# A change to a kernel

A Trainium2 kernel in raw Bass. Each change is traced through the code before it is run; then its result is given, and at the end why.

## The inputs

The reference program's inputs, by name, type and shape:

~~~text
x: float32 [8, 1024, 512]
ctx_1024: float32 [8, 1024, 512]
g_xattn: float32 [1]
g_ffn: float32 [1]
L0_xattn_w_q: float32 [512, 512]
L0_xattn_w_k: float32 [512, 512]
L0_xattn_w_v: float32 [512, 512]
L0_ffn_W1: float32 [2048, 512]
L0_ffn_b1: float32 [2048]
L0_ffn_W2: float32 [512, 2048]
L0_ffn_b2: float32 [512]
~~~

## The kernel

This version passes the check below. Parts that the changes do not touch are left out, as marked.

~~~python
from contextlib import ExitStack
import math
import concourse.bass as bass
from concourse import mybir
ALU = mybir.AluOpType
ACT = mybir.ActivationFunctionType
AX = mybir.AxisListType
F32 = mybir.dt.float32
F16 = mybir.dt.float16
I32 = mybir.dt.int32
P = 128
HI, LO = 0, 1
PASSES = ((HI, HI), (LO, HI), (HI, LO))
def gated_block(nc, x, ctxT, g_xattn, g_ffn, wqT, wkT, wv, w1T, b1c, w2T, b2, out):
    B, _, DC, S = ctxT.shape
    N, D = x.shape
    FC = b1c.shape[1]
    NT = N // P
    TB = S // P
    BODY = 2 * TB
    TURNS = NT // BODY
    GT = 4
    NG = NT // GT
    EPS = 1e-5
    NEG = -3.0e38
    XN = 2.0 ** 10
    TOP = 2.0 ** 13
    T_DOWN = 2.0 ** -18
    V_DOWN = 2.0 ** -22
    P_UP = 2.0 ** 14
    G_TOP = 2.0 ** 14
    TINY = 2.0 ** -40
# ... lines 33 to 35 left out
    with es:
        def sb(name, shape, dt=F32):
            return es.enter_context(nc.sbuf_tensor(name, shape, dt))
        def ps(name, shape, dt=F32):
            return es.enter_context(nc.psum_tensor(name, shape, dt))
        def sem(name):
            return es.enter_context(nc.semaphore(name))
# ... lines 43 to 47 left out
        v_s = sb("v_s", [P, 2, 2, TB, D], F16)
        xnT = sb("xnT", [P, 2, 2, DC, 2 * P], F16)
        x_ring = sb("x_ring", [P, 8, D])
        xn32 = sb("xn32", [P, 2, D])
        xn_s = sb("xn_s", [P, 2, 2, D], F16)
        p32 = sb("p32", [P, S])
        p_s = sb("p_s", [P, 2, 2, S], F16)
        pT = sb("pT", [P, 2, 2, TB, P], F16)
        w1_s = sb("w1_s", [P, DC, FC * P], F16)
        w2_s = sb("w2_s", [P, FC, D], F16)
        WR = 3
        WCH = 1024
# ... lines 60 to 62 left out
        b2_row = sb("b2_row", [P, D])
        b1_s = sb("b1_s", [P, FC])
# ... lines 65 to 69 left out
        mv = sb("mv", [P, 2, 2])
        var_s = sb("var_s", [P, 2])
        rstd = sb("rstd", [P, 2])
        minus_half = sb("minus_half", [P, 1])
# ... lines 74 to 77 left out
        osc = sb("osc", [P, 2])
# ... lines 79 to 98 left out
        e_ps = ps("e_ps", [P, S])
        v_ps = ps("v_ps", [P, D])
        t_ps = ps("t_ps", [P, 2, 2 * P])
        o_ps = ps("o_ps", [P, D])
# ... lines 103 to 106 left out
        ctx_in = sem("ctx_in")
        ctx_in0 = [sem(f"ctx_in0_{h}") for h in range(2)]
        w_qk_in = [sem(f"w_qk_in{c}") for c in range(DC)]
        w_v_in, small_in = sem("w_v_in"), sem("small_in")
        consts = sem("consts")
        a_mm, wqk_max, a_bound, a_bound_all = sem("a_mm"), sem("wqk_max"), sem("a_bound"), sem("a_bound_all")
        wmax, w_diag, wmax_all = sem("wmax"), sem("w_diag"), sem("wmax_all")
# ... lines 114 to 116 left out
        tanh_done = sem("tanh_done")
# ... lines 118 to 120 left out
        bn_done, aggr_done, ln_var, ln_rstd = sem("bn_done"), sem("aggr_done"), sem("ln_var"), sem("ln_rstd")
        xn_ready, xn_hi, xn_lo = sem("xn_ready"), sem("xn_hi"), sem("xn_lo")
        x_turned = [sem(f"x_turned{i}") for i in range(2)]
# ... lines 124 to 130 left out
        pv_mm, o_inv, o_scaled, o_done = sem("pv_mm"), sem("o_inv"), sem("o_scaled"), sem("o_done")
# ... lines 132 to 134 left out
        w_negs, w_ternary = sem("w_negs"), sem("w_ternary")
        x2_loaded = [sem(f"x2_loaded{i}") for i in range(8)]
        x2_biased = sem("x2_biased")
        h_mm, g_act, g_hi, g_split = sem("h_mm"), sem("g_act"), sem("g_hi"), sem("g_split")
# ... lines 139 to 142 left out
        def col(c, n=1):
            return sc[:, c:c + n]
        C_ALLW = C_ALLA + 2
        wmx = col(C_ALLW + 2, 2 * DC).rearrange("p (w c) -> p w c", w=2)
        wmp, wbound = col(C_ALLW + 2 + 2 * DC, DC), col(C_ALLW + 2 + 3 * DC)
        MAXES = m_ps[:, 0:2 * P]
        BOUND = m_ps[:, 2 * P:2 * P + 1]
        TOTALS = m_ps[:, 3 * P:3 * P + 2]
        WARM = 10
        ctx_batches = ctxT
        LN_LEAD, XT_LEAD, T_LEAD = 5, 4, 2
        FIRST_SLOT = -LN_LEAD
        W_PLAN = {NT - 15: "SS", NT - 14: "SSS", NT - 13: "SSS", NT - 12: "TSS", NT - 11: "TSS", NT - 10: "TSS",
                  NT - 9: "TSS", NT - 8: "T", NT - 7: "T", NT - 6: "T", NT - 5: "T", NT - 4: "TT", NT - 3: "TT",
                  NT - 2: "TT", NT - 1: "TT"}
        TOTAL_SLOTS = {NT - 13: 0, NT - 9: 1}
        CTX_SPLITS = {5: (0,), 6: (1, 2), 7: (3,)}
        def ctx_step(s):
            return s % TB
        W_CHUNKS = [(src, dst, k) for src, dst in ((w1T, w1_s), (w2T, w2_s)) for k in range(DC * FC * P // WCH)]
        NW = len(W_CHUNKS)
        W_STEPS = []
# ... lines 165 to 167 left out
        def w_turn(t, kind):
            return [(m, n) for m, (at, k, n) in enumerate(W_STEPS) if at == t and k == kind]
        def w_dst(n):
            _, dst, k = W_CHUNKS[n]
            return dst[:, :, :].rearrange("p a n -> p (a n)")[:, k * WCH:(k + 1) * WCH]
        PV0 = 2
        O0 = 1
        def p_turned_by(it, s):
            return it * (BODY // 2) * 32 + (s // 2 + 2) * 32
        def turned_before(it, s):
            return it * BODY * 16 + 16 * ((s + LN_LEAD) - (s + LN_LEAD) % 2)
        LN_STEPS = (1, 3, 6, 9)
        def t_bank(s):
            return t_ps[:, :, :] if s != -1 else o_ps[:, :].rearrange("p (a n) -> p a n", a=2)
        block = es.enter_context(nc.Block())
        @block.sync
        def _(sp):
            def load_x(tile):
                sp.dma_start(x_ring[:, tile], x_tiles[tile]).then_inc(x_in[tile], 16)
            load_x(0)
            for c in range(DC):
                sp.dma_start(wqk_in[:, 0, c], wqT[:, c]).then_inc(w_qk_in[c], 16)
                if c == 0:
                    load_x(1)
            for h in range(2):
                sp.dma_start(raw[:, h * 2 * S:(h + 1) * 2 * S],
                             ctx_batches[0][:, 2 * h:2 * h + 2].rearrange("p c s -> p (c s)")).then_inc(ctx_in0[h], 16)
            for t in range(2, 7):
                load_x(t)
            def load_ctx(batch):
                sp.wait_ge(ctx_split, 4 * batch)
                sp.dma_start(raw[:, :], ctx_batches[batch].rearrange("p c s -> p (c s)")).then_inc(ctx_in, 16)
            def load_weights(m):
                if m >= WR:
                    _, kind, n = W_STEPS[m - WR]
                    sp.wait_ge(w_summed if kind == "S" else w_ternary, n + 1)
                src, _, k = W_CHUNKS[W_STEPS[m][2]]
                sp.dma_start(w_in[:, m % WR], src[:, k * WCH:(k + 1) * WCH]).then_inc(w_loaded[m % WR], 16)
            def load_x2(tile, u):
                sp.dma_start(x2_in[:, u], out_tiles[tile]).then_inc(x2_loaded[u], 16)
            def turn(k, r, dst):
                sp.wait_ge(xn_lo, k + 1)
                sp.sem_inc(turn_issued, 1)
                for a in (HI, LO):
                    sp.dma_start_transpose(dst[:, a], xn_s[:, r, a]).then_inc(x_turned[r], 16)
            def turn_row(it, s, last=False):
                t = it * BODY + s
                k = t + XT_LEAD
                if last and k >= NT:
                    turn(k, s % 2, yT[:, 0, :, :, (k - NT) * P:(k - NT + 1) * P])
                    return
                if s + XT_LEAD >= 4:
                    sp.wait_ge(t_mm, k - 2)
                    sp.sem_inc(turn_free, 1)
                pr, q = ((s + XT_LEAD) // 2) % 2, (s + XT_LEAD) % 2
                turn(k, s % 2, xnT[:, pr, :, :, q * P:(q + 1) * P])
            def turn_p(it, s):
                r, w = s % 2, s % TB + 1
                sp.wait_ge(p_split, it * BODY + s + 1)
                sp.sem_inc(p_turn_issued, 1)
                sp.wait_ge(pv_mm, it * BODY + s - 1 + PV0)
                sp.sem_inc(p_turn_issued, 1)
                for a in (HI, LO):
                    sp.dma_start_transpose(pT[:, r, a, 0:w], p_s[:, r, a, 0:w * P]).then_inc(p_turned[r], 16)
            def slot(it, s, last=False):
                t = it * BODY + s
                if not last or t + XT_LEAD < NT + GT:
                    turn_row(it, s, last)
                if not last or t + 6 < NT:
                    sp.wait_ge(x2_stored[(s + 6) % 8], it * (BODY // 8) * 16 + ((s - 2) // 8 + 2) * 16)
                    sp.dma_start(x_ring[:, (s + 6) % 8], x_tiles[t + 6]).then_inc(x_in[(s + 6) % 8], 16)
                if not last or t < NT:
                    turn_p(it, s)
                if last:
                    for m, (at, _, _) in enumerate(W_STEPS):
                        if at == t + 1:
                            load_weights(m)
                sp.wait_ge(o_done, t + O0)
                sp.dma_start(out_tiles[t - 1], x_ring[:, (s - 1) % 8]).then_inc(x2_stored[(s - 1) % 8], 16)
                if s % TB == 7 and (not last or t + 9 < NT):
                    load_ctx(it * 2 + s // TB + 2)
# ... lines 249 to 266 left out
                    load_weights(m)
            for s in range(1, BODY + 1):
                slot(TURNS - 1, s, last=True)
                if s == BODY - 6:
                    sp.wait_ge(ctx_split, 4 * B)
                    for i in range(4):
                        sp.wait_ge(x2_stored[i], 2 * 16)
                        load_x2(i, i)
            for i in range(8):
                sp.wait_ge(x2_stored[i], 16 * (NT // 8 + 1))
            def group(it, gg, last=False):
                g = it * 2 + gg
                if not last or g + 1 < NG:
                    sp.wait_ge(y_done, (g + 1) * GT)
                    for i in range(GT):
                        load_x2(g * GT + GT + i, ((gg + 1) % 2) * GT + i)
                    sp.wait_ge(h_mm, g * FC + 1)
                    sp.sem_inc(turn_free, 1)
                    for i in range(GT):
                        turn(NT + GT + g * GT + i, i % 2, yT[:, (gg + 1) % 2, :, :, i * P:(i + 1) * P])
                for i in range(GT):
                    sp.wait_ge(y_done, (g + 1) * GT + i + 1)
                    sp.dma_start(out_tiles[g * GT + i], y_out[:, i]).then_inc(y_stored[i], 16)
# ... lines 290 to 294 left out
            for i in range(4):
                sp.wait_ge(y_stored[i], 16 * (NG + 1))
        @block.gpsimd
        def _(pool):
            g = nc.gpsimd
            g.memset(ones[:, :], 1.0).then_inc(consts, 1)
            g.memset(minus_half[:, :], -0.5).then_inc(consts, 1)
            g.memset(ident[:, :], 0.0).then_inc(consts, 1)
            g.memset(causal[:, :], 0.0).then_inc(consts, 1)
            pool.wait_ge(consts, 4)
            g.affine_select(out=ident[:, :], in_=ident[:, :], compare_op=ALU.not_equal, fill=1.0, base=0,
                            pattern=[[-1, P]], channel_multiplier=1).then_inc(consts, 1)
            g.affine_select(out=causal[:, :], in_=causal[:, :], compare_op=ALU.is_ge, fill=NEG, base=0,
                            pattern=[[-1, P]], channel_multiplier=1).then_inc(consts, 1)
            def norm(it, s):
                k = it * BODY + s + LN_LEAD
                r = (s + LN_LEAD) % 2
                pool.wait_ge(ln_var, k + 1)
                g.tensor_tensor(rstd[:, r:r + 1], var_s[:, r:r + 1], minus_half[:, :], ALU.pow).then_inc(ln_rstd, 1)
                pool.wait_ge(xn_hi, k + 1)
                if s + LN_LEAD >= 2:
                    pool.wait_ge(x_turned[r], turned_before(it, s))
                g.tensor_tensor(xn_s[:, r, LO], xn32[:, r], xn_s[:, r, HI], ALU.subtract).then_inc(xn_lo, 1)
            def slot(it, s, last=False):
                t = it * BODY + s
                if not last or t + LN_LEAD < NT + GT:
                    norm(it, s)
                if last and t + LN_LEAD >= NT and t + LN_LEAD < NT + GT:
                    add_bias(t + LN_LEAD - NT, t + LN_LEAD - NT)
            def add_bias(tile, u):
                pool.wait_ge(xn_ready, NT + tile + 1)
                g.tensor_tensor(x2_in[:, u], x2_in[:, u], b2_row[:, :], ALU.add).then_inc(x2_biased, 1)
            for s in range(FIRST_SLOT, 1):
                slot(0, s)
            for it in range(TURNS - 1):
                for s in range(1, BODY + 1):
                    slot(it, s)
            for s in range(1, BODY + 1):
                slot(TURNS - 1, s, last=True)
            def group(it, gg):
                for i in range(GT):
                    tile = it * 2 * GT + gg * GT + GT + i
                    r = i % 2
                    pool.wait_ge(ln_var, NT + tile + 1)
                    g.tensor_tensor(rstd[:, r:r + 1], var_s[:, r:r + 1], minus_half[:, :], ALU.pow).then_inc(ln_rstd, 1)
                    pool.wait_ge(xn_hi, NT + tile + 1)
                    pool.wait_ge(x_turned[r], 16 * (NT + tile - i % 2))
                    g.tensor_tensor(xn_s[:, r, LO], xn32[:, r], xn_s[:, r, HI], ALU.subtract).then_inc(xn_lo, 1)
                    add_bias(tile, ((gg + 1) % 2) * GT + i)
            with pool.Fori(0, NG // 2 - 1) as it:
                group(it, 0)
                group(it, 1)
            group(NG // 2 - 1, 0)
        @block.scalar
        def _(act):
            a = nc.scalar
            for c in range(DC):
                act.dma_start(wqk_in[:, 1, c], wkT[:, c]).then_inc(w_qk_in[c], 16)
            act.dma_start(wv32, wv).then_inc(w_v_in, 16)
            act.dma_start(col(C_G0), g_xattn.partition_broadcast(P)).then_inc(small_in, 16)
            act.dma_start(col(C_G1), g_ffn.partition_broadcast(P)).then_inc(small_in, 16)
            act.dma_start(b1_s[:, :], b1c).then_inc(small_in, 16)
            act.dma_start(b2_row[:, :], b2.partition_broadcast(P)).then_inc(small_in, 16)
            raw4 = raw[:, :].rearrange("p (c s) -> p c s", c=DC)
            def ctx_upper(batch, par, q):
                act.wait_ge(ctx_scaled, batch + 1)
                cols = slice(q * 2 * P, (q + 1) * 2 * P)
                a.activation(ctx_s[:, par, HI, :, cols], raw4[:, :, cols], ACT.Copy,
                             scale=csc[:, :]).then_inc(ctx_hi, 1)
            def softmax(it, s):
                t = it * BODY + s
                w = (s % TB + 1) * P
                r = s % 2
                act.wait_ge(s_bias, t + 1)
                act.wait_ge(p_split, t)
                a.activation(p32[:, 0:w], s_ps[:, 0:w], ACT.Exp, bias=ebias[:, r:r + 1],
                             scale=esc[:, (s // TB) % 2:(s // TB) % 2 + 1],
                             accum_out=rowsum[:, r:r + 1]).then_inc(p_exp, 1)
                act.wait_ge(p_exp, t + 1)
                act.wait_ge(p_turned[r], p_turned_by(it, s) - 32)
                a.activation(p_s[:, r, HI, 0:w], p32[:, 0:w], ACT.Copy, scale=P_UP).then_inc(p_hi, 1)
            def sum_weight(m, n):
                act.wait_ge(w_loaded[m % WR], 16 * (m // WR + 1))
                a.activation(w_dst(n), w_in[:, m % WR], ACT.Abs, accum_out=wsum[:, n:n + 1]).then_inc(w_summed, 1)
            def t_upper(it, s):
                pr, h = ((s + T_LEAD) // 2) % 2, s % 2
                act.wait_ge(t_mm, it * BODY + s + T_LEAD + 1)
                a.activation(tT[:, pr, HI, 2 * h:2 * h + 2], t_bank(s), ACT.Copy, scale=T_DOWN).then_inc(t_hi, 1)
            def rows_upper(it, s):
                k = it * BODY + s + LN_LEAD
                r = (s + LN_LEAD) % 2
                act.wait_ge(xn_ready, k + 1)
                if s + LN_LEAD >= 2:
                    act.wait_ge(x_turned[r], turned_before(it, s))
                a.activation(xn_s[:, r, HI], xn32[:, r], ACT.Copy).then_inc(xn_hi, 1)
            def v_upper(it, s):
                j, par = (s + 1) % TB, ((s + 1) // TB) % 2
                act.wait_ge(v_mm, it * BODY + s + 2)
                a.activation(v_s[:, par, HI, j], v_ps[:, :], ACT.Copy, scale=V_DOWN).then_inc(v_hi, 1)
            def slot(it, s, last=False):
                t = it * BODY + s
                if not last or t < NT:
                    softmax(it, s)
                if not last or t < NT - T_LEAD:
                    t_upper(it, s)
                if not last or t + LN_LEAD < NT + GT:
                    rows_upper(it, s)
                if s > 0 and (not last or t + TB < NT):
                    for q in CTX_SPLITS.get(ctx_step(s), ()):
                        ctx_upper(it * 2 + s // TB + 1, (s // TB + 1) % 2, q)
                if not last or t + 1 < NT:
                    v_upper(it, s)
                for m, n in w_turn(t, "S") if last else ():
                    sum_weight(m, n)
            rows_upper(0, -5)
            rows_upper(0, -4)
            act.wait_ge(small_in, 64)
            a.activation(col(C_TANH0, 2), col(C_G0, 2), ACT.Tanh).then_inc(tanh_done, 1)
            act.wait_ge(a_scaled, 1)
            for m in range(DC):
                act.wait_ge(a_mm, m + 1)
                a.activation(a_s[:, HI, m], a_ps[m], ACT.Copy, scale=col(C_SA)).then_inc(a_hi, 1)
            act.wait_ge(wv_scaled, 1)
            a.activation(wv_s[:, HI], wv32, ACT.Copy, scale=col(C_SW)).then_inc(wv_hi, 1)
            t_upper(0, -2)
            ctx_upper(0, 0, 0)
            t_upper(0, -1)
            rows_upper(0, -3)
            rows_upper(0, -2)
            v_upper(0, -1)
            ctx_upper(0, 0, 1)
            rows_upper(0, -1)
            slot(0, 0)
            ctx_upper(0, 0, 2)
            ctx_upper(0, 0, 3)
# ... lines 430 to 432 left out
            for s in range(1, BODY + 1):
                slot(TURNS - 1, s, last=True)
            def hidden(F, f):
                act.wait_ge(h_mm, F + 1)
                if f >= 2:
                    act.wait_ge(g_split, F - 1)
                a.activation(g32[:, f % 2], h_ps[f % 4], ACT.Gelu, bias=b1_s[:, f % FC:f % FC + 1],
                             scale=1.0 / XN).then_inc(g_act, 1)
                act.wait_ge(g_act, F + 1)
                a.activation(g_s[:, f % 4, HI], g32[:, f % 2], ACT.Copy, scale=col(C_SG)).then_inc(g_hi, 1)
            def group(it, gg, last=False):
                for f in range(FC):
                    F = it * 2 * FC + gg * FC + f
                    if not last or F + 2 < NG * FC:
                        hidden(F + 2, f + 2)
                    if f in LN_STEPS and (not last or F + FC < NG * FC):
                        i = LN_STEPS.index(f)
                        k = NT + GT + (it * 2 + gg) * GT + i
                        act.wait_ge(xn_ready, k + 1)
                        act.wait_ge(x_turned[i % 2], 16 * (k - i % 2))
                        a.activation(xn_s[:, i % 2, HI], xn32[:, i % 2], ACT.Copy).then_inc(xn_hi, 1)
# ... lines 454 to 462 left out
        def _(dve):
            v = nc.vector
            links = [0]
            def linked(ins):
                links[0] += 1
                ins.then_inc(link, 1)
                dve.wait_ge(link, links[0])
            def power_scale(mx, pw, scale, top):
                linked(v.tensor_scalar(mx, mx, TINY, None, ALU.max))
                linked(v.tensor_scalar(pw.bitcast(I32), mx.bitcast(I32), 0x7F800000, None, ALU.bitwise_and))
                linked(v.reciprocal(scale, pw))
                linked(v.tensor_scalar(scale, scale, top, None, ALU.mult))
            raw4 = raw[:, :].rearrange("p (c s) -> p c s", c=DC)
            def ctx_lower(batch, par, q):
                dve.wait_ge(ctx_hi, 4 * batch + q + 1)
                cols = slice(q * 2 * P, (q + 1) * 2 * P)
                v.scalar_tensor_tensor(out=ctx_s[:, par, LO, :, cols], in0=raw4[:, :, cols], scalar=csc[:, :],
                                       in1=ctx_s[:, par, HI, :, cols], op0=ALU.mult,
                                       op1=ALU.subtract).then_inc(ctx_split, 1)
            def weights_max(c):
                dve.wait_ge(w_qk_in[c], 32)
                v.tensor_reduce(wmx[:, :, c], wqk_in[:, :, c], AX.X, ALU.max,
                                apply_absolute_value=True).then_inc(wqk_max, 1)
            def bound_product():
                dve.wait_ge(wqk_max, DC)
                linked(v.tensor_tensor(wmp[:, :], wmx[:, 0], wmx[:, 1], ALU.mult))
                v.tensor_reduce(wbound[:, :], wmp[:, :], AX.X, ALU.add).then_inc(a_bound, 1)
            def scale_product():
                dve.wait_ge(a_bound_all, 1)
                linked(v.tensor_copy(col(C_MA), BOUND))
                power_scale(col(C_MA), col(C_PA), col(C_SA), TOP)
                v.tensor_scalar(col(C_EA), col(C_PA), 1.0 / (XN * T_DOWN * TOP * TOP * math.sqrt(D)), None,
                                ALU.mult).then_inc(a_scaled, 1)
            def product_lower():
                for m in range(DC):
                    dve.wait_ge(a_hi, m + 1)
                    v.scalar_tensor_tensor(out=a_s[:, LO, m], in0=a_ps[m], scalar=col(C_SA), in1=a_s[:, HI, m],
                                           op0=ALU.mult, op1=ALU.subtract).then_inc(a_split, 1)
            def wv_max():
                dve.wait_ge(w_v_in, 16)
                v.tensor_reduce(col(C_WMAX), wv32, AX.XY, ALU.max, apply_absolute_value=True).then_inc(wmax, 1)
                dve.wait_ge(small_in, 64)
                v.tensor_reduce(col(C_BMAX), b1_s[:, :], AX.X, ALU.max, apply_absolute_value=True).then_inc(wmax, 1)
                dve.wait_ge(wmax, 2)
                for w in range(2):
                    v.tensor_scalar(dg[:, w], ident[:, :], col(C_WMAX + w), None, ALU.mult).then_inc(w_diag, 1)
            def scale_wv():
                dve.wait_ge(wmax_all, 1)
                linked(v.tensor_reduce(col(C_ALLW, 2), MAXES.rearrange("p (w n) -> p w n", w=2), AX.X, ALU.max))
                linked(v.tensor_scalar(col(C_ALLW + 1), col(C_ALLW + 1), float(D), None, ALU.add))
                power_scale(col(C_ALLW, 2), col(C_PW, 2), col(C_SW, 2), TOP)
                v.tensor_scalar(col(C_SG), col(C_SG), G_TOP / TOP, None, ALU.mult).then_inc(wv_scaled, 1)
            def gates():
                dve.wait_ge(tanh_done, 1)
                linked(v.tensor_scalar(col(C_FW), col(C_PW), col(C_TANH0), 1.0 / (P_UP * V_DOWN * TOP * TOP),
                                       ALU.mult, ALU.mult))
                linked(v.tensor_scalar(col(C_FG), col(C_PG), col(C_TANH1), 1.0 / G_TOP, ALU.mult, ALU.mult))
                linked(v.tensor_scalar(b2_row[:, :], b2_row[:, :], col(C_TANH1), None, ALU.mult))
                linked(v.tensor_scalar(fsc[:, 0:1], col(C_FW), col(C_CP), None, ALU.mult))
            def wv_lower():
                dve.wait_ge(wv_hi, 1)
                v.scalar_tensor_tensor(out=wv_s[:, LO], in0=wv32, scalar=col(C_SW), in1=wv_s[:, HI],
                                       op0=ALU.mult, op1=ALU.subtract).then_inc(wv_split, 1)
            def ctx_half(h):
                return v.tensor_reduce(cmax[:, h:h + 1], raw[:, h * DC * S // 2:(h + 1) * DC * S // 2], AX.X, ALU.max,
                                       apply_absolute_value=True)
            def ctx_diagonal(batch):
                dve.wait_ge(ctx_max, batch + 1)
                v.scalar_tensor_tensor(out=ccol[:, :], in0=cmax[:, 0:1], scalar=TINY, in1=cmax[:, 1:2],
                                       op0=ALU.max, op1=ALU.max).then_inc(ctx_col, 1)
                dve.wait_ge(ctx_col, batch + 1)
                v.tensor_scalar(dg[:, 0], ident[:, :], ccol[:, :], None, ALU.mult).then_inc(ctx_diag, 1)
            def scale_first_ctx():
                dve.wait_ge(ctx_max_all, 1)
                linked(v.tensor_reduce(col(C_CM), MAXES[:, 0:P], AX.X, ALU.max))
                power_scale(col(C_CM), col(C_CP), col(C_CR), TOP)
                v.tensor_copy(csc[:, :], col(C_CR)).then_inc(ctx_scaled, 1)
                linked(v.tensor_scalar(esc[:, 0:1], col(C_EA), col(C_CP), None, ALU.mult))
            def ln_variance(k, r):
                v.bn_aggr(mv[:, r], bn6[:, r]).then_inc(aggr_done, 1)
                dve.wait_ge(aggr_done, k + 1)
                v.tensor_scalar(var_s[:, r:r + 1], mv[:, r, 1:2], EPS, XN ** -2, ALU.add, ALU.mult).then_inc(ln_var, 1)
            def ln_rows(k, r, src, free):
                dve.wait_ge(ln_rstd, k + 1)
                if free:
                    dve.wait_ge(xn_lo, k - 1)
                v.tensor_scalar(xn32[:, r], src, mv[:, r, 0:1], rstd[:, r:r + 1], ALU.subtract,
                                ALU.mult).then_inc(xn_ready, 1)
            def ctx_scale(batch, par, nth):
                dve.wait_ge(ctx_max_all, batch + 1)
                def after(ins, n):
                    ins.then_inc(link, 1)
                    dve.wait_ge(link, nth * 4 + links[0] + n)
# ... lines 556 to 563 left out
            def t_lower(it, s):
                pr, h = ((s + T_LEAD) // 2) % 2, s % 2
                dve.wait_ge(t_hi, it * BODY + s + T_LEAD + 1)
                v.scalar_tensor_tensor(out=tT[:, pr, LO, 2 * h:2 * h + 2], in0=t_bank(s), scalar=T_DOWN,
                                       in1=tT[:, pr, HI, 2 * h:2 * h + 2], op0=ALU.mult,
                                       op1=ALU.subtract).then_inc(t_split, 1)
            def v_lower(it, s):
                j, par = (s + 1) % TB, ((s + 1) // TB) % 2
                dve.wait_ge(v_hi, it * BODY + s + 2)
                v.scalar_tensor_tensor(out=v_s[:, par, LO, j], in0=v_ps[:, :], scalar=V_DOWN,
                                       in1=v_s[:, par, HI, j], op0=ALU.mult,
                                       op1=ALU.subtract).then_inc(v_split, 1)
            def first_rows(k):
                dve.wait_ge(x_in[k], 16)
                v.bn_stats(bn6[:, k % 2], x_ring[:, k]).then_inc(bn_done, 1)
                dve.wait_ge(bn_done, k + 1)
                ln_variance(k, k % 2)
                ln_rows(k, k % 2, x_ring[:, k], k >= 2)
            def slot(it, s, last=False):
                t = it * BODY + s
                live = not last or t < NT
# ... lines 585 to 588 left out
                if norm:
                    if not last or k < NT:
                        src = x_ring[:, (s + LN_LEAD) % 8]
                        dve.wait_ge(x_in[(s + LN_LEAD) % 8], it * 2 * 16 + ((s + LN_LEAD) // 8 + 1) * 16)
                    else:
                        src = x2_in[:, k - NT]
# ... lines 595 to 629 left out
                if s >= 1:
# ... lines 631 to 634 left out
                    v.tensor_scalar(osc[:, q:q + 1], rinv[:, q:q + 1], fsc[:, par:par + 1], None,
                                    ALU.mult).then_inc(o_scaled, 1)
                    dve.wait_ge(o_scaled, t)
                    dve.wait_ge(pv_mm, t + PV0)
                    v.scalar_tensor_tensor(out=x_ring[:, (s - 1) % 8], in0=o_ps[:, :], scalar=osc[:, q:q + 1],
                                           in1=x_ring[:, (s - 1) % 8], op0=ALU.mult, op1=ALU.add).then_inc(o_done, 1)
                if s > 0 and (not last or t + TB < NT):
                    batch, c = it * 2 + s // TB + 1, ctx_step(s)
# ... lines 643 to 658 left out
            def ternary(m, n):
# ... lines 660 to 669 left out
                if n:
                    dve.wait_ge(w_ternary, n)
                v.tensor_scalar(w_neg[:, :], w_in[:, m % WR], col(nth), None, ALU.is_lt).then_inc(w_negs, 1)
                dve.wait_ge(w_negs, n + 1)
                v.scalar_tensor_tensor(out=w_dst(n), in0=w_in[:, m % WR], scalar=col(th), in1=w_neg[:, :],
                                       op0=ALU.is_gt, op1=ALU.subtract).then_inc(w_ternary, 1)
            first_rows(0)
            weights_max(0)
            weights_max(1)
            first_rows(1)
            weights_max(2)
            weights_max(3)
            bound_product()
            scale_product()
            dve.wait_ge(consts, 6)
            wv_max()
            product_lower()
            scale_wv()
            for h in range(2):
                dve.wait_ge(ctx_in0[h], 16)
# ... lines 690 to 694 left out
            wv_lower()
            ctx_lower(0, 0, 0)
            t_lower(0, -1)
            first_rows(2)
            first_rows(3)
            v_lower(0, -1)
            ctx_lower(0, 0, 1)
            gates()
            first_rows(4)
            slot(0, 0)
            ctx_lower(0, 0, 2)
            ctx_lower(0, 0, 3)
# ... lines 707 to 709 left out
            for s in range(1, BODY + 1):
                slot(TURNS - 1, s, last=True)
            def hidden(F, f, bn_tile=None):
                if bn_tile is not None:
                    dve.wait_ge(bn_done, bn_tile + 1)
                dve.wait_ge(g_hi, F + 1)
                v.scalar_tensor_tensor(out=g_s[:, f % 4, LO], in0=g32[:, f % 2], scalar=col(C_SG),
                                       in1=g_s[:, f % 4, HI], op0=ALU.mult, op1=ALU.subtract).then_inc(g_split, 1)
            def group(it, gg, last=False):
                g = it * 2 + gg
                for f in range(FC):
                    F = g * FC + f
                    norm = f in LN_STEPS and (not last or F + FC < NG * FC)
                    if norm:
                        i = LN_STEPS.index(f)
                        u = ((gg + 1) % 2) * GT + i
                        k = NT + GT + g * GT + i
                        dve.wait_ge(x2_loaded[u], (it * 16 + 16) if gg == 0 else (it * 16 + 32))
                        v.bn_stats(bn6[:, i % 2], x2_in[:, u]).then_inc(bn_done, 1)
                    if not last or F + 2 < NG * FC:
                        hidden(F + 2, f + 2, k if norm else None)
                    if norm:
                        ln_variance(k, i % 2)
                        ln_rows(k, i % 2, x2_in[:, u], True)
                    if f == FC - 1:
                        for i in range(GT):
                            dve.wait_ge(y_mm, g * GT + i + 1)
                            dve.wait_ge(x2_biased, g * GT + i + 1)
                            dve.wait_ge(y_stored[i], (g + 1) * 16)
                            v.scalar_tensor_tensor(out=y_out[:, i], in0=y_ps[i], scalar=col(C_FG),
                                                   in1=x2_in[:, gg * GT + i], op0=ALU.mult,
                                                   op1=ALU.add).then_inc(y_done, 1)
# ... lines 742 to 749 left out
        def _(pe):
            mm = nc.tensor.matmul
            def product(m, cs):
                for c in cs:
                    pe.wait_ge(w_qk_in[c], 32)
                    last_mm = mm(a_ps[m], wqk_in[:, 0, c, m * P:(m + 1) * P], wqk_in[:, 1, c, :],
                                 start=(c == 0), stop=(c == DC - 1))
                return last_mm
            def hidden(F, f, g):
                if f % FC == 0:
                    for r in range(2):
                        pe.wait_ge(x_turned[r], 16 * (NT + (g + 1) * GT))
                if f >= 4:
                    pe.wait_ge(g_act, F - 3)
                for a in (HI, LO):
                    for c in range(DC):
                        last_mm = mm(h_ps[f % 4], w1_s[:, c, (f % FC) * P:(f % FC + 1) * P],
                                     yT[:, (f // FC) % 2, a, c, :], start=(a == HI and c == 0),
                                     stop=(a == LO and c == DC - 1))
                last_mm.then_inc(h_mm, 1)
            def spread_ctx(batch):
                pe.wait_ge(ctx_diag, batch + 1)
                mm(MAXES[:, 0:P], ones[:, :], dg[:, 0], start=True, stop=True).then_inc(ctx_max_all, 1)
            def t_product(it, s):
                pr, h = ((s + T_LEAD) // 2) % 2, s % 2
                bank = t_bank(s)
                for r in range(2):
                    pe.wait_ge(x_turned[r], it * BODY * 16 + (s + T_LEAD - h + 2) * 16)
                if s >= 0:
                    pe.wait_ge(t_split, it * BODY + s + T_LEAD)
                for dd in range(2):
                    d = 2 * h + dd
                    for n, (xa, aa) in enumerate(PASSES):
                        for c in range(DC):
                            if s == -T_LEAD and dd == 0 and n == 0:
                                pe.wait_ge(a_hi, c + 1)
                            if s == -T_LEAD and dd == 0 and aa == LO:
                                pe.wait_ge(a_split, c + 1)
                            last_mm = mm(bank[:, dd], a_s[:, aa, c, d * P:(d + 1) * P], xnT[:, pr, xa, c, :],
                                         start=(n == 0 and c == 0), stop=(n == 2 and c == DC - 1))
                last_mm.then_inc(t_mm, 1)
            def v_product(it, s):
                j, par = (s + 1) % TB, ((s + 1) // TB) % 2
                if s >= 0:
                    pe.wait_ge(ctx_split, it * 8 + (s + 1) // TB * 4 + j // 2 + 1)
                    pe.wait_ge(v_split, it * BODY + s + 1)
                for n, (ca, va) in enumerate(PASSES if s >= 0 else ((HI, HI), (HI, LO), (LO, HI))):
                    if s < 0 and n == 0:
                        pe.wait_ge(wv_hi, 1)
                        pe.wait_ge(ctx_hi, 1)
                    if s < 0 and va == LO:
                        pe.wait_ge(wv_split, 1)
                    if s < 0 and ca == LO:
                        pe.wait_ge(ctx_split, 1)
                    for c in range(DC):
                        last_mm = mm(v_ps[:, :], ctx_s[:, par, ca, c, j * P:(j + 1) * P], wv_s[:, va, c, :],
                                     start=(n == 0 and c == 0), stop=(n == 2 and c == DC - 1))
                last_mm.then_inc(v_mm, 1)
            def slot(it, s, last=False):
                t = it * BODY + s
                i = s % TB
                if not last or t < NT:
                    par, pr, q = (s // TB) % 2, (s // 2) % 2, s % 2
                    pe.wait_ge(t_split, t - q + 2)
                    pe.wait_ge(ctx_split, it * 8 + s // TB * 4 + i // 2 + 1)
                    if s >= 1:
                        pe.wait_ge(p_exp, t)
                    w = (i + 1) * P
                    for lo in range(0, w, 512):
                        hi = min(w, lo + 512)
                        for n, (ta, ca) in enumerate(PASSES):
                            for c in range(DC):
                                last_mm = mm(s_ps[:, lo:hi], tT[:, pr, ta, c, q * P:(q + 1) * P],
                                             ctx_s[:, par, ca, c, lo:hi], start=(n == 0 and c == 0),
                                             stop=(n == 2 and c == DC - 1))
                    last_mm.then_inc(s_mm, 1)
                if last and t - 1 in TOTAL_SLOTS:
                    w = TOTAL_SLOTS[t - 1]
                    pe.wait_ge(w_total, w + 1)
                    mm(TOTALS[:, w:w + 1], ones[:, :], wtot[:, w:w + 1], start=True, stop=True).then_inc(w_total_all, 1)
                if s > 0 and ctx_step(s) == 3 and (not last or t + TB < NT):
                    spread_ctx(it * 2 + s // TB + 1)
                if not last or t < NT - T_LEAD:
                    t_product(it, s)
                if last and t == NT:
                    pe.wait_ge(w_ternary, NW // 2)
                    hidden(0, 0, 0)
                    hidden(1, 1, 0)
                    hidden(2, 2, 0)
                if not last or t + 1 < NT:
                    v_product(it, s)
                if s >= 1:
                    pe.wait_ge(p_turned[(s - 1) % 2], p_turned_by(it, s - 1))
                    pe.wait_ge(v_split, t)
                    pe.wait_ge(o_done, t + O0 - 1)
                    jn, par = (s - 1) % TB, ((s - 1) // TB) % 2
                    for n, (pa, va) in enumerate(PASSES):
                        for j in range(jn + 1):
                            last_mm = mm(o_ps[:, :], pT[:, (s - 1) % 2, pa, j], v_s[:, par, va, j],
                                         start=(n == 0 and j == 0), stop=(n == 2 and j == jn))
                    last_mm.then_inc(pv_mm, 1)
            pe.wait_ge(consts, 1)
            for _ in range(WARM):
# ... lines 853 to 856 left out
            for m in range(DC):
                product(m, (2, 3)).then_inc(a_mm, 1)
                if m == 0:
                    pe.wait_ge(a_bound, 1)
                    mm(BOUND, ones[:, :], wbound[:, :], start=True, stop=True).then_inc(a_bound_all, 1)
            pe.wait_ge(w_diag, 2)
            mm(MAXES, ones[:, :], dg[:, :, :].rearrange("p w n -> p (w n)"), start=True,
               stop=True).then_inc(wmax_all, 1)
            t_product(0, -2)
            t_product(0, -1)
            spread_ctx(0)
            v_product(0, -1)
            slot(0, 0)
            for it in range(TURNS - 1):
                for s in range(1, BODY + 1):
                    slot(it, s)
            for s in range(1, BODY + 1):
                slot(TURNS - 1, s, last=True)
            pe.wait_ge(o_done, NT + O0)
            pe.wait_ge(w_ternary, NW)
            def group(it, gg, last=False):
                g = it * 2 + gg
                for f in range(FC):
                    F = g * FC + f
                    if not last or F + 3 < NG * FC:
                        hidden(F + 3, gg * FC + f + 3, g + (f + 3) // FC)
                    pe.wait_ge(g_split, F + 1)
                    for i in range(GT):
                        if f == 0:
                            pe.wait_ge(y_done, g * GT + i + 1)
                        for a in (HI, LO):
                            last_mm = mm(y_ps[i], g_s[:, f % 4, a, i * P:(i + 1) * P], w2_s[:, f, :],
                                         start=(f == 0 and a == HI), stop=(f == FC - 1 and a == LO))
                        if f == FC - 1:
                            last_mm.then_inc(y_mm, 1)
            with pe.Fori(0, NG // 2 - 1) as it:
                group(it, 0)
                group(it, 1)
            group(NG // 2 - 1, 0, last=True)
            group(NG // 2 - 1, 1, last=True)
def kernel(x, ctx_1024, g_xattn, g_ffn, L0_xattn_w_q, L0_xattn_w_k, L0_xattn_w_v, L0_ffn_W1, L0_ffn_b1,
# ... lines 898 to 901 left out
    B, S, D = x.shape
    C = D // P
    def chunks(a):
        return np.ascontiguousarray(a.reshape(a.shape[0] // P, P, -1).transpose(1, 0, 2))
# ... lines 906 to 919 left out
    args = {n: nc.dram_tensor(f"in_{n}", a.shape, mybir.dt.from_np(a.dtype), kind="ExternalInput").ap()
            for n, a in arrays.items()}
    out = nc.dram_tensor("out_y", (B * S, D), F32, kind="ExternalOutput").ap()
# ... lines 923 to 926 left out
~~~

## The check

Each version is built for the chip and then run in the instruction-level simulator with its race detector on. The run must end, and the outputs must be finite and agree with the reference within bounds. A version can fail by a data race, a semaphore race, a deadlock, NaN or inf, wrong values, a read of memory that it has not written, or a refusal by the build. The simulator fills memory that was never written with NaN and refuses most reads of bytes that still belong to an earlier tile. The race detector takes semaphore waits and drains, with what follows from them, as order. Queue order serves between TensorE's matmuls and transposes, except in the row-tile case below; on another engine it does not order a compute instruction's write after an earlier compute instruction's read, whatever the distance. It also counts as data races, when nothing orders them, two engines on one PSUM bank and 32-partition quadrant, reads included; two matmuls from different row tiles of one tiling mode into one bank and quadrant; and two Pool instructions in which different Q7 cores both read or both write the same 16 partitions, the cores being counted from each operand's start partition. A wait on an engine's compute instruction covers its earlier compute instructions. Most reads of SBUF or PSUM bytes last written under another tensor's name are refused, padding included.

## Change 1, to the kernel above

~~~diff
--- before.py
+++ after.py
@@ -107,7 +107,7 @@
         ctx_in = sem("ctx_in")
         ctx_in0 = [sem(f"ctx_in0_{h}") for h in range(2)]
         w_qk_in = [sem(f"w_qk_in{c}") for c in range(DC)]
-        w_v_in, small_in = sem("w_v_in"), sem("small_in")
+        w_v_in, small_in, b1_in = sem("w_v_in"), sem("small_in"), sem("b1_in")
         consts = sem("consts")
         a_mm, wqk_max, a_bound, a_bound_all = sem("a_mm"), sem("wqk_max"), sem("a_bound"), sem("a_bound_all")
         wmax, w_diag, wmax_all = sem("wmax"), sem("w_diag"), sem("wmax_all")
@@ -153,8 +153,8 @@
         LN_LEAD, XT_LEAD, T_LEAD = 5, 4, 2
         FIRST_SLOT = -LN_LEAD
         W_PLAN = {NT - 15: "SS", NT - 14: "SSS", NT - 13: "SSS", NT - 12: "TSS", NT - 11: "TSS", NT - 10: "TSS",
-                  NT - 9: "TSS", NT - 8: "T", NT - 7: "T", NT - 6: "T", NT - 5: "T", NT - 4: "TT", NT - 3: "TT",
-                  NT - 2: "TT", NT - 1: "TT"}
+                  NT - 9: "TSS", NT - 8: "TT", NT - 7: "T", NT - 6: "T", NT - 5: "T", NT - 4: "TT", NT - 3: "TT",
+                  NT - 2: "T", NT - 1: "TT"}
         TOTAL_SLOTS = {NT - 13: 0, NT - 9: 1}
         CTX_SPLITS = {5: (0,), 6: (1, 2), 7: (3,)}
         def ctx_step(s):
@@ -176,9 +176,15 @@
             return it * (BODY // 2) * 32 + (s // 2 + 2) * 32
         def turned_before(it, s):
             return it * BODY * 16 + 16 * ((s + LN_LEAD) - (s + LN_LEAD) % 2)
-        LN_STEPS = (1, 3, 6, 9)
+        LN_STEPS = (0, 2, 4, 7)
         def t_bank(s):
-            return t_ps[:, :, :] if s != -1 else o_ps[:, :].rearrange("p (a n) -> p a n", a=2)
+            if s == -1:
+                return o_ps[:, :].rearrange("p (a n) -> p a n", a=2)
+            if s == 0:
+                return e_ps[:, 0:D].rearrange("p (a n) -> p a n", a=2)
+            return t_ps[:, :, :]
+        def o_bank(last, s):
+            return e_ps[:, 0:D] if last and s == BODY else o_ps[:, :]
         block = es.enter_context(nc.Block())
         @block.sync
         def _(sp):
@@ -189,10 +195,12 @@
                 sp.dma_start(wqk_in[:, 0, c], wqT[:, c]).then_inc(w_qk_in[c], 16)
                 if c == 0:
                     load_x(1)
+            load_x(2)
+            load_x(3)
             for h in range(2):
                 sp.dma_start(raw[:, h * 2 * S:(h + 1) * 2 * S],
                              ctx_batches[0][:, 2 * h:2 * h + 2].rearrange("p c s -> p (c s)")).then_inc(ctx_in0[h], 16)
-            for t in range(2, 7):
+            for t in range(4, 7):
                 load_x(t)
             def load_ctx(batch):
                 sp.wait_ge(ctx_split, 4 * batch)
@@ -267,7 +275,7 @@
                     load_weights(m)
             for s in range(1, BODY + 1):
                 slot(TURNS - 1, s, last=True)
-                if s == BODY - 6:
+                if s == BODY - 8:
                     sp.wait_ge(ctx_split, 4 * B)
                     for i in range(4):
                         sp.wait_ge(x2_stored[i], 2 * 16)
@@ -297,6 +305,10 @@
         @block.gpsimd
         def _(pool):
             g = nc.gpsimd
+            g.dma_start(b1_s[:, :], b1c).then_inc(b1_in, 16)
+            g.dma_start(col(C_G0), g_xattn.partition_broadcast(P)).then_inc(small_in, 16)
+            g.dma_start(col(C_G1), g_ffn.partition_broadcast(P)).then_inc(small_in, 16)
+            g.dma_start(b2_row[:, :], b2.partition_broadcast(P)).then_inc(small_in, 16)
             g.memset(ones[:, :], 1.0).then_inc(consts, 1)
             g.memset(minus_half[:, :], -0.5).then_inc(consts, 1)
             g.memset(ident[:, :], 0.0).then_inc(consts, 1)
@@ -324,8 +336,23 @@
             def add_bias(tile, u):
                 pool.wait_ge(xn_ready, NT + tile + 1)
                 g.tensor_tensor(x2_in[:, u], x2_in[:, u], b2_row[:, :], ALU.add).then_inc(x2_biased, 1)
-            for s in range(FIRST_SLOT, 1):
-                slot(0, s)
+            def first_rows(k):
+                r = k % 2
+                pool.wait_ge(ln_var, k + 1)
+                g.tensor_tensor(rstd[:, r:r + 1], var_s[:, r:r + 1], minus_half[:, :], ALU.pow).then_inc(ln_rstd, 1)
+                pool.wait_ge(ln_rstd, k + 1)
+                g.tensor_scalar(xn32[:, r], x_ring[:, k], mv[:, r, 0:1], rstd[:, r:r + 1], ALU.subtract,
+                                ALU.mult).then_inc(xn_ready, 1)
+                pool.wait_ge(xn_ready, k + 1)
+                pool.wait_ge(xn_hi, k + 1)
+                pool.wait_ge(x_turned[r], turned_before(0, k - LN_LEAD))
+                g.tensor_tensor(xn_s[:, r, LO], xn32[:, r], xn_s[:, r, HI], ALU.subtract).then_inc(xn_lo, 1)
+            slot(0, -5)
+            slot(0, -4)
+            first_rows(2)
+            first_rows(3)
+            first_rows(4)
+            slot(0, 0)
             for it in range(TURNS - 1):
                 for s in range(1, BODY + 1):
                     slot(it, s)
@@ -351,10 +378,6 @@
             for c in range(DC):
                 act.dma_start(wqk_in[:, 1, c], wkT[:, c]).then_inc(w_qk_in[c], 16)
             act.dma_start(wv32, wv).then_inc(w_v_in, 16)
-            act.dma_start(col(C_G0), g_xattn.partition_broadcast(P)).then_inc(small_in, 16)
-            act.dma_start(col(C_G1), g_ffn.partition_broadcast(P)).then_inc(small_in, 16)
-            act.dma_start(b1_s[:, :], b1c).then_inc(small_in, 16)
-            act.dma_start(b2_row[:, :], b2.partition_broadcast(P)).then_inc(small_in, 16)
             raw4 = raw[:, :].rearrange("p (c s) -> p c s", c=DC)
             def ctx_upper(batch, par, q):
                 act.wait_ge(ctx_scaled, batch + 1)
@@ -408,22 +431,23 @@
                     sum_weight(m, n)
             rows_upper(0, -5)
             rows_upper(0, -4)
-            act.wait_ge(small_in, 64)
-            a.activation(col(C_TANH0, 2), col(C_G0, 2), ACT.Tanh).then_inc(tanh_done, 1)
             act.wait_ge(a_scaled, 1)
             for m in range(DC):
                 act.wait_ge(a_mm, m + 1)
                 a.activation(a_s[:, HI, m], a_ps[m], ACT.Copy, scale=col(C_SA)).then_inc(a_hi, 1)
+                if m == 1:
+                    rows_upper(0, -3)
+            rows_upper(0, -2)
             act.wait_ge(wv_scaled, 1)
             a.activation(wv_s[:, HI], wv32, ACT.Copy, scale=col(C_SW)).then_inc(wv_hi, 1)
             t_upper(0, -2)
+            t_upper(0, -1)
+            act.wait_ge(small_in, 48)
+            a.activation(col(C_TANH0, 2), col(C_G0, 2), ACT.Tanh).then_inc(tanh_done, 1)
             ctx_upper(0, 0, 0)
-            t_upper(0, -1)
-            rows_upper(0, -3)
-            rows_upper(0, -2)
+            rows_upper(0, -1)
             v_upper(0, -1)
             ctx_upper(0, 0, 1)
-            rows_upper(0, -1)
             slot(0, 0)
             ctx_upper(0, 0, 2)
             ctx_upper(0, 0, 3)
@@ -501,7 +525,7 @@
             def wv_max():
                 dve.wait_ge(w_v_in, 16)
                 v.tensor_reduce(col(C_WMAX), wv32, AX.XY, ALU.max, apply_absolute_value=True).then_inc(wmax, 1)
-                dve.wait_ge(small_in, 64)
+                dve.wait_ge(b1_in, 16)
                 v.tensor_reduce(col(C_BMAX), b1_s[:, :], AX.X, ALU.max, apply_absolute_value=True).then_inc(wmax, 1)
                 dve.wait_ge(wmax, 2)
                 for w in range(2):
@@ -573,12 +597,16 @@
                 v.scalar_tensor_tensor(out=v_s[:, par, LO, j], in0=v_ps[:, :], scalar=V_DOWN,
                                        in1=v_s[:, par, HI, j], op0=ALU.mult,
                                        op1=ALU.subtract).then_inc(v_split, 1)
-            def first_rows(k):
+            def first_stats(k):
                 dve.wait_ge(x_in[k], 16)
+                if k >= 2:
+                    dve.wait_ge(xn_ready, k - 1)
                 v.bn_stats(bn6[:, k % 2], x_ring[:, k]).then_inc(bn_done, 1)
                 dve.wait_ge(bn_done, k + 1)
                 ln_variance(k, k % 2)
-                ln_rows(k, k % 2, x_ring[:, k], k >= 2)
+            def first_rows(k):
+                first_stats(k)
+                ln_rows(k, k % 2, x_ring[:, k], False)
             def slot(it, s, last=False):
                 t = it * BODY + s
                 live = not last or t < NT
@@ -636,7 +664,7 @@
                                     ALU.mult).then_inc(o_scaled, 1)
                     dve.wait_ge(o_scaled, t)
                     dve.wait_ge(pv_mm, t + PV0)
-                    v.scalar_tensor_tensor(out=x_ring[:, (s - 1) % 8], in0=o_ps[:, :], scalar=osc[:, q:q + 1],
+                    v.scalar_tensor_tensor(out=x_ring[:, (s - 1) % 8], in0=o_bank(last, s), scalar=osc[:, q:q + 1],
                                            in1=x_ring[:, (s - 1) % 8], op0=ALU.mult, op1=ALU.add).then_inc(o_done, 1)
                 if s > 0 and (not last or t + TB < NT):
                     batch, c = it * 2 + s // TB + 1, ctx_step(s)
@@ -680,9 +708,11 @@
             weights_max(2)
             weights_max(3)
             bound_product()
+            first_stats(2)
             scale_product()
             dve.wait_ge(consts, 6)
             wv_max()
+            first_stats(3)
             product_lower()
             scale_wv()
             for h in range(2):
@@ -695,12 +725,11 @@
             wv_lower()
             ctx_lower(0, 0, 0)
             t_lower(0, -1)
-            first_rows(2)
-            first_rows(3)
+            first_stats(4)
             v_lower(0, -1)
             ctx_lower(0, 0, 1)
             gates()
-            first_rows(4)
+            dve.wait_ge(xn_ready, 5)
             slot(0, 0)
             ctx_lower(0, 0, 2)
             ctx_lower(0, 0, 3)
@@ -775,7 +804,7 @@
                 bank = t_bank(s)
                 for r in range(2):
                     pe.wait_ge(x_turned[r], it * BODY * 16 + (s + T_LEAD - h + 2) * 16)
-                if s >= 0:
+                if s >= 1:
                     pe.wait_ge(t_split, it * BODY + s + T_LEAD)
                 for dd in range(2):
                     d = 2 * h + dd
@@ -823,29 +852,32 @@
                                              ctx_s[:, par, ca, c, lo:hi], start=(n == 0 and c == 0),
                                              stop=(n == 2 and c == DC - 1))
                     last_mm.then_inc(s_mm, 1)
+                if s > 0 and (not last or t < NT - T_LEAD):
+                    t_product(it, s)
+                if last and t == NT:
+                    pe.wait_ge(w_ternary, NW // 2)
+                    hidden(0, 0, 0)
+                    hidden(1, 1, 0)
+                    hidden(2, 2, 0)
+                    pe.wait_ge(o_done, NT - 1 + O0)
+                    hidden(3, 3, 0)
+                if not last or t + 1 < NT:
+                    v_product(it, s)
                 if last and t - 1 in TOTAL_SLOTS:
                     w = TOTAL_SLOTS[t - 1]
                     pe.wait_ge(w_total, w + 1)
                     mm(TOTALS[:, w:w + 1], ones[:, :], wtot[:, w:w + 1], start=True, stop=True).then_inc(w_total_all, 1)
                 if s > 0 and ctx_step(s) == 3 and (not last or t + TB < NT):
                     spread_ctx(it * 2 + s // TB + 1)
-                if not last or t < NT - T_LEAD:
-                    t_product(it, s)
-                if last and t == NT:
-                    pe.wait_ge(w_ternary, NW // 2)
-                    hidden(0, 0, 0)
-                    hidden(1, 1, 0)
-                    hidden(2, 2, 0)
-                if not last or t + 1 < NT:
-                    v_product(it, s)
                 if s >= 1:
                     pe.wait_ge(p_turned[(s - 1) % 2], p_turned_by(it, s - 1))
                     pe.wait_ge(v_split, t)
-                    pe.wait_ge(o_done, t + O0 - 1)
+                    if not last or t < NT:
+                        pe.wait_ge(o_done, t + O0 - 1)
                     jn, par = (s - 1) % TB, ((s - 1) // TB) % 2
                     for n, (pa, va) in enumerate(PASSES):
                         for j in range(jn + 1):
-                            last_mm = mm(o_ps[:, :], pT[:, (s - 1) % 2, pa, j], v_s[:, par, va, j],
+                            last_mm = mm(o_bank(last, s), pT[:, (s - 1) % 2, pa, j], v_s[:, par, va, j],
                                          start=(n == 0 and j == 0), stop=(n == 2 and j == jn))
                     last_mm.then_inc(pv_mm, 1)
             pe.wait_ge(consts, 1)
@@ -865,6 +897,7 @@
             t_product(0, -2)
             t_product(0, -1)
             spread_ctx(0)
+            t_product(0, 0)
             v_product(0, -1)
             slot(0, 0)
             for it in range(TURNS - 1):
@@ -872,18 +905,18 @@
                     slot(it, s)
             for s in range(1, BODY + 1):
                 slot(TURNS - 1, s, last=True)
-            pe.wait_ge(o_done, NT + O0)
             pe.wait_ge(w_ternary, NW)
             def group(it, gg, last=False):
                 g = it * 2 + gg
                 for f in range(FC):
                     F = g * FC + f
-                    if not last or F + 3 < NG * FC:
-                        hidden(F + 3, gg * FC + f + 3, g + (f + 3) // FC)
+                    if not last or F + 4 < NG * FC:
+                        hidden(F + 4, gg * FC + f + 4, g + (f + 4) // FC)
                     pe.wait_ge(g_split, F + 1)
                     for i in range(GT):
                         if f == 0:
                             pe.wait_ge(y_done, g * GT + i + 1)
+                            pe.wait_ge(o_done, NT + O0)
                         for a in (HI, LO):
                             last_mm = mm(y_ps[i], g_s[:, f % 4, a, i * P:(i + 1) * P], w2_s[:, f, :],
                                          start=(f == 0 and a == HI), stop=(f == FC - 1 and a == LO))
~~~

### Trace

1. The diff in order.
- New semaphore `b1_in`.
- `W_PLAN`: "TT" at NT-8, "T" at NT-2.
- `LN_STEPS` becomes (0, 2, 4, 7).
- `t_bank(0)` and the last `o_bank` move to `e_ps[:, 0:D]`.
- SP: x tiles 2 and 3 load earlier, and the first `load_x2` calls move from s = BODY-6 to BODY-8.
- Pool: four DMAs move here (`b1_s`, two `sc` columns, `b2_row`), and `first_rows` for k = 2..4 writes `xn32`.
- ACT: those DMAs go, and `rows_upper`, `t_upper` and Tanh are reordered.
- DVE: `wv_max` waits on `b1_in`, `first_rows` is split into `first_stats`, and `o_bank` is read.
- PE slot: t_product, hidden and v_product come before TOTALS and spread_ctx; `hidden(3, 3, 0)` is new; one `o_done` wait is made conditional.
- PE prologue: `t_product(0, 0)` is early.
- PE FFN: look-ahead 3 becomes 4 (`hidden(F + 4, ...)`), and the `o_done` wait moves inside. This touches `h_ps`, `g_s`, `h_mm`, `g_split`.

2. Small loads. `b1_in` gets one DMA, 16, and `wv_max` waits 16. `small_in` gets three, 48, and ACT waits 48 before Tanh. `gates()` reads `b2_row` after `tanh_done`, so it inherits that wait. Each total is the full sum, which the Trainium skill on DMA requires.

3. W_PLAN counts. T steps before: 4 + 4 + 8 = 16. After: 4 + 5 + 7 = 16. With DC = 4, and 16 matching NW, the half is 8. The first w2 ternary (n = 8) moves to NT-5, after the PE total of `TOTAL_SLOTS[NT - 9]` in slot NT-8. The body of ternary is partly left out; the printed counts agree.

4. Does Pool overwrite `xn32[:, 0]` at k = 2 while its own k = 0 subtract reads it? Queue order would not cover this. Before the write stands `pool.wait_ge(ln_rstd, k + 1)`, a wait for 3 on Pool's own pow, which comes after the k = 0 subtract. That wait covers Pool's earlier compute instructions. ACT's k = 0 read was covered by `xn_hi` 1. For `mv`, DVE k = 4 waits `xn_ready` 3, after Pool read `mv[:, 0]`. DVE `slot(0, 0)` follows `dve.wait_ge(xn_ready, 5)`. These close.

5. Is there a prologue cycle? PE `t_product(0, 0)` needs `x_turned` 64 on both rings, so tiles 0..3. Tile 2 needs ACT `rows_upper(0, -3)`, after `a_hi` 2, and DVE `first_stats(2)`, which sits before `scale_product`. Tile 3 needs `first_stats(3)`, before `product_lower`, and `rows_upper(0, -2)`, after the fourth `a_hi`. None of these waits on a PE instruction behind `t_product(0, 0)`. Tile 4 needs `first_stats(4)`, after `ctx_lower(0, 0, 0)` and `t_lower(0, -1)`; its ACT side precedes `v_upper(0, -1)`. No cycle appears.

6. `e_ps` in the prologue. The aliases of `e_ps` are in lines 103-106, left out. If it once held `a_ps`, `t_product(0, -2)` waits `a_split` to 4 before any later PE write, so those reads are over. At the end, `o_bank(True, BODY)` is used by PE and DVE alike, and y matmuls wait `o_done` NT + O0. `hidden(3, 3, 0)` waits `o_done` NT - 1 + O0, which DVE gives in slot NT-1 from an earlier PE result. No contradiction is printed.

7. Early x2 loads at s = 8. `ctx_split` 4B is reached with DVE split q = 3 in s = 7 of the last turn, and SP's slot 8 already waited `o_done`. `x2_stored[i]` at 32 is the store of tiles 0..3. This closes.

8. `LN_STEPS` (0, 2, 4, 7). DVE at f = 0 waits `x2_loaded`; SP issues that load after `y_done` (g+1)*GT, which comes from DVE's previous group. PE's wait for the next group's `x_turned` now falls at f = 12, while the last LN step is f = 7 and needs `h_mm` only through hidden index 9. No cycle.

9. `h_ps` with look-ahead 4. In step F, `hidden(F + 4)` waits `pe.wait_ge(g_act, F - 3)` with its own index F' = F + 4, so `g_act` F + 1. That is the Gelu of index F, the previous user of `h_ps[f % 4]`. The `h_ps` slot is free.

10. `g_s` with look-ahead 4. Writers: ACT `a.activation(g_s[:, f % 4, HI], ...)` and DVE `out=g_s[:, f % 4, LO]`. Reader: the PE y matmul `g_s[:, f % 4, a, ...]` in step F. The slot of index F' was last read by y step F' - 4. What holds ACT until that read is over? ACT's waits in hidden(F') are `h_mm` F' + 1, `g_split` F' - 1 and its own `g_act`.
Before the change, hidden(F') was issued in PE step F' - 3, after the y matmuls of step F' - 4. The Trainium skill on the TensorE says matmuls start and complete in program order, so `h_mm` F' + 1 proved those reads done.
After the change, hidden(F') is issued in PE step F' - 4, before that step's y matmuls.

11. By hand, F' = 4. PE in group 0, f = 0: `hidden(4, 4, ...)`, whose last matmul makes `h_mm` 5. Then come `pe.wait_ge(g_split, 1)`, `y_done` and `o_done`, then the y matmuls reading `g_s[:, 0]`. ACT in step f = 2: `h_mm` ≥ 5 is met by the matmul ahead of y step 0; `g_split` ≥ 3 comes from DVE; `g_act` ≥ 5 is its own. ACT then writes `g_s[:, 0, HI]`. DVE waits `g_hi` 5 and writes `g_s[:, 0, LO]`. Neither wait implies y step 0.
A middle case, F' = 10: `h_mm` 11 comes in PE step 6 before y step 6 reads `g_s[:, 2]`, and ACT writes `g_s[:, 2, HI]` on it. The last, F' = NG*FC - 1, is issued in step NG*FC - 5 with the same gap.

12. Could another wait order it? `g_split` and `g_hi` circulate between DVE and ACT only. ACT's LN steps wait `xn_ready` and `x_turned`; SP's turns wait `h_mm` g*FC + 1 and `y_done` of the previous group, neither of which includes y step 0 of this group. The first later `h_mm` that proves y step 0 done is 6, from hidden(5), and hidden(4) does not wait for it. The suspicion stands: PE's read and ACT's overwrite of `g_s` are unordered.

13. Weighing. The prologue changes and the deadlock questions close on printed lines. The use of `e_ps` rests on unprinted aliases but is guarded consistently. The `g_s` overwrite lacks an ordering edge on every schedule, beginning at the first FFN group, so a detector that goes by semaphore order should report it there. Wrong values could follow, but the race would be met first. The forecast is a data race on `g_s` between the y matmuls and ACT.

Verdict before the run: it fails with a data race (chance of passing: 4 in 100).

### Result

The version failed with a data race.

~~~text
RaceCondition: Single-core race (core 0)
WRITE(v_s) without proper synchronization with prior op READ(v_s) which is PE instruction #4399, but this WRITE is only synchronized with PE instructions through #4398.
Prior Instruction I-11090 :  PE Matmult wait:S[o_done]>=65 out=[dt.float32@s_ps_set:[[1024, 128], [1, 512]]] in=[dt.float16@w2_s_set:[[8192, 128], [1, 512]], dt.float16@v_s_set:[[16384, 128], [1, 128]]] start_tensor_calc=True stop_tensor_calc=False tile_size=(128, 128) tile_position=(0, 0) 
Current Instruction I-2944 : ACT Activation wait:S[g_act]>=R[Activation_tmp_2938] out=[dt.float16@v_s_set:[[16384, 128], [1, 512]]] in=[dt.float32@g32_set:[[1024, 128], [1, 512]], 0, dt.float32@sc_set+12:[[40, 128], [1, 1]], 0] func=ActivationFunctionType.Copy  update:S[g_hi]++1
~~~

## Trying a fix

Steps 10 to 12 found it: the message's READ, PE #4399 behind `o_done` 65, is y step 0 reading `g_s` (reported as `v_s`), the WRITE is ACT's Copy, and #4398 ends `hidden(4)`. Issuing `hidden(F + 4)` after y step F restores the proof for ACT and DVE.

~~~diff
--- before.py
+++ after.py
@@ -911,6 +911,4 @@
                 for f in range(FC):
                     F = g * FC + f
-                    if not last or F + 4 < NG * FC:
-                        hidden(F + 4, gg * FC + f + 4, g + (f + 4) // FC)
                     pe.wait_ge(g_split, F + 1)
                     for i in range(GT):
@@ -923,4 +921,6 @@
                         if f == FC - 1:
                             last_mm.then_inc(y_mm, 1)
+                    if not last or F + 4 < NG * FC:
+                        hidden(F + 4, gg * FC + f + 4, g + (f + 4) // FC)
             with pe.Fori(0, NG // 2 - 1) as it:
                 group(it, 0)
~~~

`h_mm` F' + 1 again follows y step F' - 4, covering ACT's write and, through `g_hi`, DVE's. PE keeps `hidden(3, 3, 0)` early; thereafter the order is y0, h4, y1, h5, as in the passing kernel, so every hidden product is still issued once and no new wait cycle appears. The remaining risk is a second fault in the prologue or in the `e_ps` aliases, whose declarations are left out. Most printed guards there hold, so passing is likelier than not. Chance of passing: 82 in 100.

The patched version passed the check.

The run confirms that moving `hidden(F + 4, ...)` below the y matmuls clears the race; the patched version was not run on a chip. The patch cures the fault. It gives up issuing `hidden(F + 4)` ahead of y step F, so only `hidden(3, 3, 0)` stays early. A separate semaphore for finished y steps, waited on by ACT before its Copy, could keep that overlap; no run tested it.

## Why change 1 failed

The Trainium skill's TensorE page says matmuls start and complete in program order, so an `h_mm` count proves only the reads issued before it. With look-ahead 3, `hidden(4)` came in step 1, behind y step 0, and ACT's unchanged waits sufficed. No other printed wait supplies that order. The overview page calls unsynced concurrent access a real hazard, so a chip could read new values too. Whether timing would hide it is not run.

The trace in hindsight. Steps 10 to 12 decided it. Steps 10 and 11 hold. Step 12 is wrong to say that `g_split` and `g_hi` circulate between DVE and ACT only, since PE waits on `g_split` before each y step. Its conclusion stands, because PE raises neither semaphore, and for index 4 what `g_split` 3 and `g_hi` 5 pass on from PE reaches only through `h_mm` 5, which comes ahead of y step 0. Recounted: 16 T steps before and after, `x_turned` 64 for tiles 0..3, and step f = 2 for ACT's fifth hidden index. Step 3 leaned on `ternary` and step 6 on the `e_ps` aliases, both partly unprinted. The patched version keeps the `e_ps` banks, the early loads and the new `LN_STEPS`, so those doubts close for the check only.

To carry over. When an instruction that raises a semaphore is issued earlier, recheck every buffer whose reuse relied on that semaphore coming after other work on the same engine: here `h_ps` stayed guarded by `g_act`, but `g_s` had relied on `h_mm` coming after the y matmuls.
